# A change to a kernel

A Trainium2 kernel in raw Bass. Each change is traced through the code before it is run; then its result is given, and at the end why.

## The inputs

The reference program's inputs, by name, type and shape:

~~~text
x: float32 [8, 512, 256]
ctx_1024: float32 [8, 512, 256]
mask_Bx1xSxS2_ik1: int32 [8, 1, 512, 512]
L0_attn_ln_w: float32 [256]
L0_attn_ln_b: float32 [256]
L0_attn_in_proj_w: float32 [1288, 256]
L0_attn_conv_w: float32 [768, 4]
L0_attn_conv_b: float32 [768]
L0_attn_dt_bias: float32 [8]
L0_attn_A_log: float32 [8]
L0_attn_D: float32 [8]
L0_attn_norm_w: float32 [512]
L0_attn_out_proj_w: float32 [256, 512]
L0_xattn_adj: float32 [512, 512]
L0_xattn_Wq: float32 [256, 256]
L0_xattn_bq: float32 [256]
L0_xattn_Wk: float32 [256, 256]
L0_xattn_bk: float32 [256]
L0_xattn_Wv: float32 [256, 256]
L0_xattn_bv: float32 [256]
L0_xattn_Wo: float32 [256, 256]
L0_xattn_bo: float32 [256]
L0_ffn_tile_sigs: float32 [8, 32]
L0_ffn_W: float32 [8, 256, 256]
L0_ffn_b: float32 [8, 256]
~~~

## The kernel

This version passes the check below. Parts that the changes do not touch are left out, as marked.

~~~python
from contextlib import ExitStack
import numpy as np
import concourse.bass as bass
from concourse import mybir
F32 = mybir.dt.float32
F32R = mybir.dt.float32r
I32 = mybir.dt.int32
U32 = mybir.dt.uint32
ALU = mybir.AluOpType
ACT = mybir.ActivationFunctionType
AX = mybir.AxisListType
P = 128
B, S, E = 8, 512, 256
C = S // P
KE = E // P
DI, DS, NH, HD, DC = 512, 128, 8, 64, 4
KI = DI // P
CT = (DI + 2 * DS) // P
AH, AD = 16, 16
# ... lines 20 to 23 left out
UNITS = C * AH
GROUPS = C * G
HP = AH // 2
PRE = 3
RING = 4
# ... lines 29 to 32 left out
NT = 8
PD = 32
EPS = 1e-5
MASKED = -1e30
SEG = 32
# ... lines 38 to 49 stand in the diff
STAGES = {
    ("ln1",): {"dve": -1130, "pool": -1180}, ("ln2",): {"dve": -1070}, ("ln2r",): {"dve": -725, "pool": -695, "sp": -325},
    ("lnT",): {"pe": -1000, "act": -990}, ("dt1",): {"pe": -965, "act": -950, "dve": -935}, ("dtT",): {"pe": -950, "act": -965}, ("bc", 4): {"pe": -915, "act": -915},
    ("conv", 4): {"pool": -840}, ("bc", 5): {"pe": -865, "act": -855}, ("conv", 5): {"dve": -840}, ("bc", 0): {"pe": -830, "act": -840},
# ... lines 54 to 89 left out
FIRST = {
# ... lines 91 to 124 left out
    ("inter", 3): {"pe": -125, "dve": -88}, ("sdec", 3): {"pool": 420}, ("intra", 3): {"pe": -85, "dve": -36}, ("state", 3): {"pe": 450, "dve": 650},
    ("gate", 3): {"act": 152, "dve": -15}, ("gate2", 3): {"dve": 190, "pool": 250}, ("o", 3): {"pe": -70, "act": -36},
    ("x1", 3): {"pe": 200, "dve": 270, "pool": 404}, ("xq", 3): {"dve": 280, "pool": 740}, ("q1", 3): {"pe": 405, "act": 382},
    ("q2", 3): {"pe": 540, "act": 517}, ("qsplit", 3): {"dve": 835, "sp": 667}, ("qin", 3): {"sp": 915}, ("cwb",): {"dve": -1800},
# ... lines 129 to 136 stand in the diff
        todo = []
        for b in range(B):
            for stage, where in STAGES.items():
# ... lines 140 to 152 left out
S_BANKS = 3
# ... lines 154 to 164 left out
def build(nc, t):
    ctx = ExitStack()
    with ctx:
        def sb(name, shape, dt=F32):
            return ctx.enter_context(nc.sbuf_tensor(name, shape, dt))
        def sem(name):
# ... lines 171 to 184 stand in the diff
        lnw, lnb = sb("lnw", [P, KE]), sb("lnb", [P, KE])
        cw, cb = sb("cw", [P, CT, DC]), sb("cb", [P, CT])
        dtb, nega = sb("dtb", [P, C, NH]), sb("nega", [P, NH])
# ... lines 188 to 195 left out
        st, mv, ve, rs = sb("st", [P, C, 6]), sb("mv", [P, C, 2]), sb("ve", [P, C, 2]), sb("rs", [P, C, 2])
        xnr = sb("xnr", [P, 2, C, E])
# ... lines 198 to 207 stand in the diff
        L = sb("L", [P, NH, P])
# ... lines 209 to 215 stand in the diff
        tap = ygT
        state = sb("state", [P, NH, HD])
        sdec = state
        ss, se, rr = sb("ss", [P, 1]), sb("se", [P, 1]), sb("rr", [P, 1])
        st2, mv2, ve2, r2 = sb("st2", [P, 6]), sb("mv2", [P, 2]), sb("ve2", [P, 1]), sb("r2", [P, 1])
        kf = zt
        kp = sb("kp", [P, 2, KE, S], F32R)
        xqT, qf = sb("xqT", [P, KE, P]), sb("qf", [P, KE, P])
        qp = sb("qp", [P, 2, KE, P], F32R)
        vas = [sb(f"va_{i}", [P, C, AH, VW]) for i in range(2)]
        ams = [sb(f"am_{i}", [P, C, S]) for i in range(2)]
        q_st = sb("q_st", [P, 2, AH, P], F32R)
        k_st = sb("k_st", [P, HP, S], F32R)
        T = sb("T", [P, RING, S])
# ... lines 230 to 234 left out
        OnT = sb("OnT", [P, KE, P])
        row_of, expert_of = sb("row_of", [P, BLOCKS], I32), sb("expert_of", [P, BLOCKS], I32)
# ... lines 237 to 250 stand in the diff
        ps = [ctx.enter_context(nc.psum_tensor(f"ps{i}", [P, 512], F32)) for i in range(S_BANKS)]
        pt = [ctx.enter_context(nc.psum_tensor(f"pt{i}", [P, 512], F32)) for i in range(2)]
        po = ctx.enter_context(nc.psum_tensor("po", [P, 512], F32))
        ident_in, ln_in, w_in, consts, kv_in, more_consts = (sem(n) for n in ("ident_in", "ln_in", "w_in", "consts", "kv_in", "more_consts"))
        m_full = [sem(f"m_full{k}") for k in range(M_BANKS)]
        m_read = [sem(f"m_read{k}") for k in range(M_BANKS)]
        setup = {n: sem(f"setup_{n}") for n in ("act", "dve", "pool", "scaled", "pad", "zeros", "sums")}
        PER = dict(
            x_loaded=16, ctx_loaded=16, mask_loaded0=16, mask_loaded1=16, stats=C, mean_var=C, var_eps=2, rstd=1, normed=C, ln_x=C, residual=1,
            conv_pool=0, tap_product=0, conv_dve=0, tanh=CT, silu=CT, z_tanh=C, dt_step=12, dt_exp=1, dt_series=2, dt_ready=4, gram_masked=C, decay_mask=2 * C, L=2 * C,
# ... lines 261 to 264 left out
            pv=GROUPS, sums_out=C, sums_turned=C, recip=C, heads_normed=C,
            x2_out0=16 * 2, x2_out1=16 * 2)
        sems = {n: sem(n) for n in PER}
        def at(name, b, k):
            return max(b * PER[name] + k, 0)
# ... lines 270 to 273 left out
        def full(name, b):
            return m_full[tile(name, b) % M_BANKS]
        def read(name, b):
            return m_read[tile(name, b) % M_BANKS]
        def latest(names, b):
            return max((n for n in names if (n, b) in M_TILES), key=lambda n: M_TILES[n, b], default=names[0])
        def full_at(name, b):
            return tile(name, b) // M_BANKS + 1 if b >= 0 else 0
        def read_at(name, b):
            return full_at(name, b)
        def free_at(name, b):
# ... lines 285 to 293 stand in the diff
            rcol[_k] = rt[:, _n:_n + _w]
            _n += _w
        tmp = kp[:, :, :, :].rearrange("p o k s -> p (o k s)").bitcast(F32)
        pos_e, sig_e = tmp[0:PD, 0:S], tmp[0:PD, S:S + NT]
        LEFT, RIGHT, OH, ST = 0, 800, 960, 1000
# ... lines 299 to 316 left out
        def evac_by(u):
            return "evac_dve" if u % AH in EVAC_DVE else "evac_act"
        def evac_at(u):
            return u // AH * (len(EVAC_DVE) if u % AH in EVAC_DVE else AH - len(EVAC_DVE)) + sum(1 for w in range(u % AH + 1) if (w in EVAC_DVE) == (u % AH in EVAC_DVE))
# ... lines 321 to 329 left out
        with nc.allow_non_contiguous_dma("vectors of weights, once"), nc.Block() as block:
            @block.sync
            def _(sp):
# ... lines 333 to 357 left out
                def m(stg, b):
                    k = stg[0]
                    if k == "ln2r" and b + 1 < B:
                        sp.wait_ge(sems["normed"], at("normed", b, C))
# ... lines 362 to 364 left out
                        sp.wait_ge(sems["k_out"], at("k_out", b, 16 * 4))
# ... lines 366 to 369 left out
                        sp.wait_ge(sems["row_max"], at("row_max", b - 1, 0))
# ... lines 371 to 376 left out
                                sp.dma_start(k_d[b, hl, kt * P:(kt + 1) * P, :], kp[:, hl, kt, :].bitcast(F32)).then_inc(sems["k_out"], 16)
                    if stg == ("v", 1) and b + 1 < B:
                        last = latest([("k", 0), ("k", 1), ("v", 0), ("v", 1)], b)
# ... lines 380 to 388 left out
                    if k == "kin":
                        g = stg[1]
                        sp.wait_ge(sems["k_out"], at("k_out", b, 16 * 4))
# ... lines 392 to 397 left out
                        q_in(b, c)
# ... lines 399 to 412 stand in the diff
                    return pe.matmul(out, lhsT, rhs, start=first, stop=last)
# ... lines 414 to 429 left out
                        pe.wait_ge(sems["normed"], at("normed", b, C))
# ... lines 431 to 494 left out
                        pe.wait_ge(sems["silu"], at("silu", b, CT))
# ... lines 496 to 526 left out
                        pe.wait_ge(sems["y_gated"], at("y_gated", b, c + 1))
# ... lines 528 to 594 left out
                    pe.wait_ge(sems["row_max"], at("row_max", a, u + 1 - S_BANKS))
# ... lines 596 to 603 left out
                    ins.then_inc(sems["turned"], 1)
                def pv(a, n):
# ... lines 606 to 612 left out
                    for u in range(HG * n, HG * (n + 1)):
                        if u == HG * (n + 1) - 1 or evac_by(u) != evac_by(HG * (n + 1) - 1):
                            pe.wait_ge(sems[evac_by(u)], at(evac_by(u), a, evac_at(u)))
# ... lines 616 to 621 left out
                    ins.then_inc(sems["pv"], 1)
                def turn_out(a, qt):
                    pe.wait_ge(sems["sums_out"], at("sums_out", a, qt + 1))
# ... lines 625 to 630 stand in the diff
                        score(a, u)
                    b, v = divmod(s_ - LEAD - LAG, UNITS)
# ... lines 633 to 637 left out
                    if 0 <= a < B and v % HG == 0:
                        pv(a, v // HG)
                    a, v = divmod(s_ - LEAD - OUT - 1, UNITS)
                    if 0 <= a < B and v % AH == 0:
# ... lines 642 to 667 stand in the diff
                    act.dma_start(dst, src).then_inc(loaded, 16)
                def m(stg, b):
# ... lines 670 to 678 left out
                    if k == "lnT":
                        last = latest([("bc", i) for i in range(CT)] + [("z", c) for c in range(C)], b - 1)
                        act.wait_ge(full(last, b - 1), full_at(last, b - 1))
# ... lines 682 to 687 stand in the diff
                        act.copy(th[:, 0, 0:P], bank(("dtT",), b)[:, 0:P]).then_inc(read(("dtT",), b), 1)
                    if k == "dt1":
# ... lines 690 to 744 left out
                        act.wait_ge(sems["y_gated"], at("y_gated", b, c + 1))
                        act.activation(sq[:, :], yg[:, :, :].rearrange("p h d -> p (h d)"), ACT.Square, accum_out=ss[:, :]).then_inc(sems["sumsq"], 1)
# ... lines 747 to 779 left out
                def silu(b, mt):
                    act.wait_ge(sems[conv_by(mt, b)], taps_at(mt, b, DC))
                    act.wait_ge(sems["silu"], at("silu", b, mt_order(mt) - 1))
                    act.activation(th[:, mt_order(mt) % 2, :], xc[:, mt, :], ACT.Tanh).then_inc(sems["tanh"], 1)
                def evac(a, v):
                    n = v // HG
                    act.wait_ge(sems["turned"], at("turned", a, v + 1))
                    act.wait_ge(sems["pv"], at("pv", a, n - 1))
                    act.copy(PT[:, n % 2, v % HG, :, :].rearrange("p k i -> p (k i)"), pt[v % 2][:, :]).then_inc(sems["evac_act"], 1)
                def take_sums(a, qt):
# ... lines 790 to 795 stand in the diff
                for s_ in range(SLOTS):
                    a, u = divmod(s_ - LEAD, UNITS)
# ... lines 798 to 802 left out
                    a, v = divmod(s_ - LEAD - OUT, UNITS)
                    if 0 <= a < B and v % AH == 0:
# ... lines 805 to 825 stand in the diff
                    ins.then_inc(step["f_routed"], 1)
                    routed[0] += 1
# ... lines 828 to 839 left out
                product = bank(stg, b)
# ... lines 841 to 856 left out
                    then(dve.tensor_tensor(before, over(segs, [P, NT, NT], 1), rcol["before"].rearrange("p (a b) -> p a b", b=NT), ALU.mult))
# ... lines 858 to 888 left out
                    dve.tensor_copy(row_of[:, :], held).then_inc(step["f_rows"], 1)
            @block.vector
            def _(dve):
# ... lines 892 to 899 left out
                def m(stg, b):
# ... lines 901 to 925 left out
                            dve.bn_stats(st[:, c, :], x_in[:, c, :]).then_inc(sems["stats"], 1)
                        dve.wait_ge(sems["ln_x"], at("ln_x", b, 0))
                        for c in range(C):
                            dve.wait_ge(sems["stats"], at("stats", b, c + 1))
# ... lines 930 to 934 left out
                        dve.wait_ge(sems["rstd"], at("rstd", b, 1))
# ... lines 936 to 938 left out
                            dve.tensor_scalar(xn[:, c, :], x_in[:, c, :], mv[:, c, 0:1], rs[:, c, 1:2], ALU.subtract, ALU.mult).then_inc(sems["normed"], 1)
# ... lines 940 to 943 left out
                            dve.tensor_scalar(xr[:, c, :], x_in[:, c, :], mv[:, c, 0:1], rs[:, c, 0:1], ALU.subtract, ALU.mult).then_inc(sems["ln_x"], 1)
# ... lines 945 to 990 left out
                        dve.wait_ge(sems["y_gated"], at("y_gated", b, c))
# ... lines 992 to 997 left out
                            dve.wait_ge(sems["pv"], at("pv", b - 1, 0))
# ... lines 999 to 1017 left out
                        dve.tensor_tensor(Gm[:, :], bank(("gb", c), b)[:, 0:P], triu[:, :], ALU.mult).then_inc(sems["gram_masked"], 1)
                        dve.tensor_copy(Bt[:, :], bank(("gb", c), b)[:, P:2 * P]).then_inc(read(("gb", c), b), 1)
# ... lines 1020 to 1032 left out
                            dve.wait_ge(sems["y_gated"], at("y_gated", b, c))
# ... lines 1034 to 1036 left out
                            dve.tensor_tensor(ti[:, :, :], v3(bank(("inter", c), b)[:, :]), ecum[:, 0, c, :].rearrange("p (h o) -> p h o", o=1).broadcast_to([P, NH, HD]), ALU.mult).then_inc(read(("inter", c), b), 1)
# ... lines 1038 to 1043 left out
                            dve.wait_ge(sems["y_gated"], at("y_gated", b, 0))
# ... lines 1045 to 1047 left out
                        dve.tensor_tensor(ti[:, :, :], v3(bank(("intra", c), b)[:, :]), src[:, :, :], ALU.add).then_inc(read(("intra", c), b), 1)
# ... lines 1049 to 1053 left out
                                dve.tensor_tensor(state[:, :, :], v3(bank(("state", c), b)[:, :]), sdec[:, :, :], ALU.add).then_inc(read(("state", c), b), 1)
                            else:
                                dve.wait_ge(full(("inter", C - 1), b - 1), full_at(("inter", C - 1), b - 1))
                                dve.tensor_copy(state[:, :, :], v3(bank(("state", c), b)[:, :])).then_inc(read(("state", c), b), 1)
                    if k == "gate":
                        c = stg[1]
                        dve.wait_ge(sems["sumsq"], at("sumsq", b, c))
# ... lines 1061 to 1066 left out
                        dve.tensor_tensor(yg[:, :, :], ti[:, :, :], zs[:, :].rearrange("p (h d) -> p h d", d=HD), ALU.mult).then_inc(sems["y_gated"], 1)
# ... lines 1068 to 1070 left out
                        dve.wait_ge(sems["sumsq"], at("sumsq", b, c + 1))
# ... lines 1072 to 1095 left out
                    if k == "ksplit":
                        dve.wait_ge(sems["k_out"], at("k_out", b, 0))
# ... lines 1098 to 1100 left out
                        for ct in range(KE):
                            dve.wait_ge(sems["k_high"], at("k_high", b, ct + 1))
                            dve.tensor_tensor(kp[:, 1, ct, :], kf[:, ct, :], kp[:, 0, ct, :].bitcast(F32), ALU.subtract).then_inc(sems["k_low"], 1)
                    if k == "qsplit":
                        c = stg[1]
                        dve.wait_ge(sems["q_out"], at("q_out", b, 16 * 4 * c))
                        dve.wait_ge(sems["q_biased"], at("q_biased", b, c + 1))
                        dve.wait_ge(read(("q", c), b), read_at(("q", c), b))
# ... lines 1109 to 1119 stand in the diff
                    dve.wait_ge(full(last, b - 1), full_at(last, b - 1))
                    dve.wait_ge(read(("bc", mt), b), read_at(("bc", mt), b))
                    dve.tensor_scalar(xc[:, mt, :], src[:, 0:S], cw[:, mt, 0:1], cb[:, mt:mt + 1], ALU.mult, ALU.add).then_inc(sems["conv_dve"], 1)
                    for j in range(1, DC):
                        dve.wait_ge(sems["conv_dve"], taps_at(mt, b, j))
                        dve.scalar_tensor_tensor(xc[:, mt, :], src[:, j:j + S], cw[:, mt, j:j + 1], xc[:, mt, :], ALU.mult, ALU.add).then_inc(sems["conv_dve"], 1)
                def silu(b, mt):
                    i = mt_order(mt)
                    dve.wait_ge(sems["tanh"], at("tanh", b, i + 1))
                    dve.scalar_tensor_tensor(xc[:, mt, :], th[:, i % 2, :], 1.0, xc[:, mt, :], ALU.add, ALU.mult).then_inc(sems["silu"], 1)
# ... lines 1130 to 1133 left out
                    dve.wait_ge(sems["turned"], at("turned", a, u + 1 - RING))
                    dve.wait_ge(sems["score"], at("score", a, u + 1))
                    dve.tensor_tensor_reduce(T[:, u % RING, :], ps[(a * UNITS + u) % S_BANKS][:, :], ams[a % 2][:, qt, :], -1.0, 3e38, ALU.add, ALU.min, nmx[:, u % RING:u % RING + 1]).then_inc(sems["row_max"], 1)
                def evac(a, v):
                    n = v // HG
                    dve.wait_ge(sems["turned"], at("turned", a, v + 1))
                    dve.wait_ge(sems["pv"], at("pv", a, n - 1))
# ... lines 1141 to 1152 left out
                for s_ in range(SLOTS):
# ... lines 1154 to 1159 left out
                    a, v = divmod(s_ - LEAD - OUT - 2, UNITS)
                    if 0 <= a < B and v % AH == 0:
# ... lines 1162 to 1196 stand in the diff
                    pool.memset(vas[i][:, :, :, :], 0.0).then_inc(setup["pool"], 1)
                    pool.wait_ge(setup["pool"], 2 * i + 1)
                    pool.memset(vas[i][:, :, :, AD:AD + 1], 1.0).then_inc(setup["pool"], 1)
                def conv(b, mt):
# ... lines 1201 to 1203 left out
                    last = latest([("gb", C - 1), ("xt", C - 1), ("inter", C - 1)], b - 1)
                    pool.wait_ge(full(last, b - 1), full_at(last, b - 1))
                    pool.wait_ge(full(("out", C - 1), b - 1), full_at(("out", C - 1), b - 1))
                    pool.wait_ge(read(("bc", mt), b), read_at(("bc", mt), b))
                    pool.tensor_scalar(xc[:, mt, :], src[:, 0:S], cw[:, mt, 0:1], cb[:, mt:mt + 1], ALU.mult, ALU.add).then_inc(sems["conv_pool"], 1)
                    for j in range(1, DC):
                        pool.wait_ge(sems["conv_pool"], DC * n + j if j > 1 else DC * n)
                        pool.tensor_scalar(tap[:, :, :].rearrange("p k i -> p (k i)"), src[:, j:j + S], cw[:, mt, j:j + 1], 0.0, ALU.mult, ALU.add).then_inc(sems["tap_product"], 1)
                        pool.wait_ge(sems["conv_pool"], DC * n + j)
                        pool.wait_ge(sems["tap_product"], (DC - 1) * n + j)
                        pool.tensor_tensor(xc[:, mt, :], xc[:, mt, :], tap[:, :, :].rearrange("p k i -> p (k i)"), ALU.add).then_inc(sems["conv_pool"], 1)
                def m(stg, b):
# ... lines 1216 to 1220 left out
                        pool.tensor_tensor(rs[:, :, :].rearrange("p c k -> p (c k)"), ve[:, :, :].rearrange("p c k -> p (c k)"), nhalf[:, 0:2 * C], ALU.pow).then_inc(sems["rstd"], 1)
                    if k == "ln2r":
                        pool.wait_ge(sems["ln_x"], at("ln_x", b, C))
# ... lines 1224 to 1242 left out
                            pool.wait_ge(sems["y_gated"], at("y_gated", b, c))
# ... lines 1244 to 1265 left out
                    if k == "gate2":
                        c = stg[1]
                        if c:
                            pool.wait_ge(read(("out", c - 1), b), read_at(("out", c - 1), b))
                        else:
                            pool.wait_ge(read(("out", C - 1), b - 1), read_at(("out", C - 1), b - 1))
                        pool.wait_ge(sems["meansq"], at("meansq", b, c + 1))
                        pool.tensor_tensor(rr[:, :], se[:, :], nhalf[:, 0:1], ALU.pow).then_inc(sems["gate_rstd"], 1)
                    if k == "x1":
                        c = stg[1]
# ... lines 1276 to 1323 stand in the diff
    ang = np.arange(S, dtype=np.float32)[:, None] * div
    pe = np.zeros((S, PD), np.float32)
    pe[:, 0::2], pe[:, 1::2] = np.sin(ang), np.cos(ang)
    return pe
def _route_table():
    p, t_ = np.arange(P), np.arange(NT)
    rows = dict(slot=np.arange(P), first=NT - t_, seg_at=SEG * np.arange(S // SEG), seg=np.arange(SEGS), before=(t_[None, :] < t_[:, None]).reshape(-1),
# ... lines 1331 to 1333 left out
def _arrays(x, ctx_1024, mask_Bx1xSxS2_ik1, **w):
# ... lines 1335 to 1339 left out
    return dict(
# ... lines 1341 to 1343 left out
        wz=lay(ip[:DI].T), wxbc=lay(ip[DI:DI + CT * P].T), wdt=lay(ip[DI + CT * P:].T),
# ... lines 1345 to 1349 left out
        w_f=lay(n["ffn_W"].transpose(2, 0, 1)), b_f=lay(n["ffn_b"]), sigs=lay(n["ffn_tile_sigs"].T), pe=lay(_positions().T), rt=_route_table(),
        ident=np.eye(P, dtype=np.float32), triu=(row <= col).astype(np.float32), stril=(row > col).astype(np.float32),
# ... lines 1352 to 1362 left out
~~~

## The check

Each version is built for the chip and then run in the instruction-level simulator with its race detector on. The run must end, and the outputs must be finite and agree with the reference within bounds. A version can fail by a data race, a semaphore race, a deadlock, NaN or inf, wrong values, a read of memory that it has not written, or a refusal by the build. The simulator fills memory that was never written with NaN and refuses most reads of bytes that still belong to an earlier tile.

## Change 1, to the kernel above

~~~diff
--- before.py
+++ after.py
@@ -38,12 +38,23 @@
 SEGS = S // SEG + NT
 BLOCKS = SEGS * SEG // P
 PAIRS = BLOCKS * B // 2
-BUFS = 5
 ROW = B * E
+LAST = B - 1
+AHEAD = 4
+PAIR = [(k, n) for k in range(AHEAD) for n in range(B // 2 - 1)] + [(k, B // 2 - 1) for k in range(AHEAD)] + [(k, n) for k in range(AHEAD, BLOCKS) for n in range(B // 2)]
+ROWS = [[(k, j) for j in range(B - 1)] for k in range(AHEAD)] + [[(k, B - 1) for k in range(AHEAD)]] + [[(k, j) for j in range(B)] for k in range(AHEAD, BLOCKS)]
+SUMMED = [max(i for i, (kk, n) in enumerate(PAIR) if kk == k) + 1 for k in range(BLOCKS)]
+STATS_IN = 3
+PLACED_IN = 2
+STATS_AT = [(g, (2 * n, 2 * n + 1)) for g in range(STATS_IN, AHEAD) for n in range(B // 2)] + [(None, None)] * 2 + [(AHEAD, range(AHEAD))] + [
+    (g, (2 * n, 2 * n + 1)) for g in range(AHEAD + 1, BLOCKS + 1) for n in range(B // 2)]
+def rows_of(i):
+    k, n = PAIR[i]
+    return k + 1 if k >= AHEAD else AHEAD if n == B // 2 - 1 else k
 RT = dict(slot=P, first=NT, seg_at=S // SEG, seg=SEGS, before=NT * NT, block_at=BLOCKS - 1, blk=BLOCKS, blk_slot=BLOCKS, pos1=C)
 CONV_ORDER = (4, 5, 0, 1, 2, 3)
 ROUTE_B = B - 2
-ONCE = {"cwb": 0, "prep": 0, "rload": ROUTE_B, "r0": ROUTE_B, "r1": ROUTE_B, "r2": ROUTE_B, "r3": ROUTE_B}
+ONCE = {"cwb": 0, "prep": 0, "rload": ROUTE_B, "r0": ROUTE_B, "r1": ROUTE_B, "r2": ROUTE_B, "r3": ROUTE_B, **{k: LAST for k in ("fw", "fb", "fg", "fs", "fr", "fl")}}
 def conv_split(b):
     return ((4, 1), (5, 0, 2, 3)) if b == 0 else ((4, 0, 2, 3), (5, 1))
 TICKS = 20
@@ -129,8 +140,20 @@
     ("prep",): {"dve": -1639}, ("rload",): {"sp": 775}, ("r0",): {"act": -2570}, ("r1",): {"pe": -2260, "dve": -1430}, ("r2",): {"pe": 1685, "dve": -45},
     ("r3",): {"pe": 200, "dve": -1425},
 }
+STAGES.update({("fw",): {"sp": 880}, ("fb",): {"pool": 600}})
+STAGES.update({("fg", k): {"pool": tick} for k, tick in enumerate((700, 820, 740, 780))})
+STAGES.update({("fs", k, n): {"dve": 980 + 80 * k + 20 * n} for k in range(STATS_IN) for n in range(B // 2)})
+STAGES.update({("fr", k): {"pool": 1045 + 80 * k} for k in range(STATS_IN)})
+STAGES.update({("fl", k, j): {"act": (1000, 1120)[k] + 20 * j} for k in range(PLACED_IN) for j in range(P // SEG)})
 LEAD = 96
 SLOTS = LEAD + B * UNITS + 16
+F_AT = SLOTS - 13
+F_PACE = 3
+def pairs_at(s_, ahead):
+    i, r = divmod(s_ - F_AT + ahead, F_PACE)
+    return [i] * (r == 0 and 0 <= i < PAIRS)
+def pairs_left(ahead):
+    return range((SLOTS - 1 - F_AT + ahead) // F_PACE + 1, PAIRS)
 def schedule():
     when = {e: [[] for _ in range(SLOTS)] for e in ("sp", "pe", "act", "dve", "pool")}
     for e in when:
@@ -171,14 +194,16 @@
             return ctx.enter_context(nc.semaphore(name))
         q_d = nc.dram_tensor("q_d", (B, C, 2, E, P), F32, kind="Internal").ap()
         k_d = nc.dram_tensor("k_d", (B, 2, E, S), F32, kind="Internal").ap()
-        x2_d = nc.dram_tensor("x2_d", (S, ROW), F32, kind="Internal").ap()
+        x2_early = nc.dram_tensor("x2_early", (S, LAST * E), F32, kind="Internal").ap()
+        x2_late = nc.dram_tensor("x2_late", (S, E), F32, kind="Internal").ap()
         ident = sb("ident", [P, P])
         triu = sb("triu", [P, P])
         stril = sb("stril", [P, P], F32R)
         ones = sb("ones", [P, P])
         nhalf = sb("nhalf", [P, 8])
-        wxbc = sb("wxbc", [P, KE, CT * P])
-        wz = sb("wz", [P, KE, DI])
+        proj = sb("proj", [P, KE * CT * P + KE * DI + PRE * (DC - 1 + S)])
+        wxbc = proj[:, 0:KE * CT * P].rearrange("p (k n) -> p k n", k=KE)
+        wz = proj[:, KE * CT * P:KE * CT * P + KE * DI].rearrange("p (k n) -> p k n", k=KE)
         wdt = sb("wdt", [P, KE, P // C])
         wout = sb("wout", [P, KI, E])
         wq, wk, wv, wo = (sb(n, [P, KE, E]) for n in ("wq", "wk", "wv", "wo"))
@@ -198,10 +223,11 @@
         xn, xr = xnr[:, 0, :, :], xnr[:, 1, :, :]
         x1, xq = sb("x1", [P, C, E]), xr
         xnT = sb("xnT", [P, KE, S])
-        pre = sb("pre", [P, PRE, DC - 1 + S])
+        pre = proj[:, KE * CT * P + KE * DI:].rearrange("p (n s) -> p n s", n=PRE)
         xc = sb("xc", [P, CT, S])
-        th, sq = sb("th", [P, 2, S]), sb("sq", [P, DI])
-        zt, zs = sb("zt", [P, 2, DI]), sb("zs", [P, DI])
+        tsz = sb("tsz", [P, 2 * S + 2 * DI])
+        th, sq, zs = tsz[:, 0:2 * S].rearrange("p (n s) -> p n s", n=2), tsz[:, 2 * S:2 * S + DI], tsz[:, 2 * S + DI:]
+        zt = sb("zt", [P, 2, DI])
         dts = sb("dts", [P, 8, C, NH])
         dt, dA = sb("dt", [P, C, NH]), sb("dA", [P, C, NH])
         ecum = sb("ecum", [P, 2, C, NH])
@@ -209,7 +235,8 @@
         dmask = sb("dmask", [P, 2, NH, P], F32R)
         dA2 = sb("dA2", [P, 2, C, NH], F32R)
         Gm, Bt = sb("Gm", [P, P]), sb("Bt", [P, DS])
-        xt, xdt, xw = (sb(n, [P, NH, HD]) for n in ("xt", "xdt", "xw"))
+        x3 = sb("x3", [P, 3, NH, HD])
+        xt, xdt, xw = x3[:, 0, :, :], x3[:, 1, :, :], x3[:, 2, :, :]
         xD = xt
         ti, yg = sb("ti", [P, NH, HD]), sb("yg", [P, NH, HD])
         ygT = sb("ygT", [P, KI, P])
@@ -237,14 +264,15 @@
         seg_expert = sb("seg_expert", [1, SEGS], I32)
         flat = PT[:, :, :, :, :].rearrange("p o h k i -> p (o h k i)")
         rt = kp[:, :, :, :].rearrange("p o k s -> p (o k s)").bitcast(F32)[:, 528:528 + sum(RT.values())]
-        w_f = flat[:, 0:KE * NT * E].rearrange("p (k t e) -> p k t e", k=KE, t=NT)
+        w_f = proj[:, 0:KE * NT * E].rearrange("p (k t e) -> p k t e", k=KE, t=NT)
         x_f = [kp[:, :, :, :].rearrange("p o k s -> p (o k s)").bitcast(F32), xnr[:, :, :, :].rearrange("p o c e -> p (o c e)"),
                xc[:, :, :].rearrange("p c s -> p (c s)")[:, 0:ROW], xio[:, :, :].rearrange("p i n -> p (i n)"),
-               T[:, :, :].rearrange("p r s -> p (r s)")]
-        seg_w = [ap[:, :, :].rearrange("p c s -> p (c s)").rearrange("p (j k e) -> p j k e", j=P // SEG, k=KE) for ap in ams]
-        b_f = pre[:, :, :].rearrange("p n s -> p (n s)")[:, 0:BLOCKS * E].rearrange("p (k e) -> p k e", e=E)
+               flat[:, 0:ROW], flat[:, ROW:2 * ROW]]
+        seg_w = [ap.rearrange("p (j k e) -> p j k e", j=P // SEG, k=KE) for ap in (
+            ams[0][:, :, :].rearrange("p c s -> p (c s)"), tsz[:, :], ams[1][:, :, :].rearrange("p c s -> p (c s)"), T[:, :, :].rearrange("p r s -> p (r s)"))]
+        b_f = x3[:, :, :, :].rearrange("p o h d -> p (o h d)")[:, 0:BLOCKS * E].rearrange("p (k e) -> p k e", e=E)
         n_f, t_f = zt, xnT
-        small = ti[:, :, :].rearrange("p h d -> p (h d)").rearrange("p (b n) -> p b n", b=2)
+        small = ti[:, :, :].rearrange("p h d -> p (h d)")[:, 0:10 * B * BLOCKS].rearrange("p (b n) -> p b n", b=BLOCKS)
         st_f, mv_f = small[:, :, 0:6 * B], small[:, :, 6 * B:8 * B]
         ve_f, r_f = small[:, :, 8 * B:9 * B], small[:, :, 9 * B:10 * B]
         pm = [ctx.enter_context(nc.psum_tensor(f"pm{i}", [P, 512], F32)) for i in range(M_BANKS)]
@@ -285,9 +313,9 @@
             return tile(name, b) // M_BANKS
         step = {n: sem(n) for n in (
             "f_signs", "f_routed", "f_onehot", "f_tables", "f_rows", "f_w", "f_placed", "f_b",
-            "f_stats", "f_mean_var", "f_var_eps", "f_rstd", "f_normed", "f_turned", "f_copied", "f_product", "f_sum", "f_biased")}
-        f_in = [sem(f"f_in{i}") for i in range(BUFS)]
-        f_out = [sem(f"f_out{i}") for i in range(BUFS)]
+            "f_stats", "f_mean_var", "f_var_eps", "f_rstd", "f_normed", "f_turned", "f_copied", "f_product", "f_sum", "f_biased", "f_x2_late", "f_out")}
+        f_in = [sem(f"f_in{k}") for k in range(BLOCKS)]
+        f_in_late = [sem(f"f_in_late{k}") for k in range(BLOCKS)]
         route_loads = sem("route_loads")
         rcol, _n = {}, 0
         for _k, _w in RT.items():
@@ -399,14 +427,20 @@
                     if k == "op":
                         q = stg[1]
                         sp.wait_ge(read(stg, b), read_at(stg, b))
-                        sp.dma_start(x2_d[q * P:(q + 1) * P, b * E:(b + 1) * E], x1[:, q, :]).then_inc(sems[f"x2_out{q % 2}"], 16)
+                        if b < LAST:
+                            sp.dma_start(x2_early[q * P:(q + 1) * P, b * E:(b + 1) * E], x1[:, q, :]).then_inc(sems[f"x2_out{q % 2}"], 16)
+                        else:
+                            sp.dma_start(x2_late[q * P:(q + 1) * P, :], x1[:, q, :]).then_inc(step["f_x2_late"], 16)
+                    if k == "fw":
+                        last = latest([("bc", i) for i in range(CT)] + [("z", c) for c in range(C)], b)
+                        sp.wait_ge(full(last, b), full_at(last, b))
+                        sp.wait_ge(sems["conv_dve"], DC * sum(len(conv_split(i)[1]) for i in range(B)))
+                        sp.wait_ge(sems["conv_pool"], DC * sum(len(conv_split(i)[0]) for i in range(B)))
+                        sp.dma_start(w_f, t["w_f"].rearrange("(k p) t e -> p k t e", p=P)).then_inc(step["f_w"], 16)
                 for s_ in range(SLOTS):
                     for stg, b in WHEN["sp"][s_]:
                         m(stg, b)
-                sp.wait_ge(sems["pv"], at("pv", B, 0))
-                sp.dma_start(w_f, t["w_f"].rearrange("(k p) t e -> p k t e", p=P)).then_inc(step["f_w"], 16)
-                for i in range(BUFS):
-                    sp.wait_ge(f_out[i], 16 * len(range(i, BLOCKS, BUFS)))
+                sp.wait_ge(step["f_out"], 16 * BLOCKS)
             @block.tensor
             def _(pe):
                 def mm(out, lhsT, rhs, first, last):
@@ -625,6 +659,30 @@
                     for g in range(G):
                         ins = pe.transpose(po[:, g * P:(g + 1) * P], OTs[:, g * P:(g + 1) * P], ident[:, :])
                     ins.then_inc(sems["sums_turned"], 1)
+                def pair(i):
+                    pe.wait_ge(step["f_normed"], 2 * (i + 1))
+                    pe.wait_ge(step["f_copied"], max(0, i - 1))
+                    if i < 2:
+                        pe.wait_ge(sems[evac_by(UNITS - 2 + i)], at(evac_by(UNITS - 2 + i), LAST, evac_at(UNITS - 2 + i)))
+                    for q in range(2 * KE):
+                        ins = pe.transpose(pt[i % 2][:, q * P:(q + 1) * P], n_f[:, i % 2, q * P:(q + 1) * P], ident[:, :])
+                    ins.then_inc(step["f_turned"], 1)
+                    if i:
+                        product(i - 1)
+                def product(i):
+                    pe.wait_ge(step["f_placed"], P // SEG * (PAIR[i][0] + 1))
+                    pe.wait_ge(step["f_copied"], i + 1)
+                    pe.wait_ge(step["f_sum"], max(0, i - 1))
+                    if i < 2:
+                        pe.wait_ge(sems["row_max"], at("row_max", B, 0))
+                    for h in range(2):
+                        for kt in range(KE):
+                            for j in range(P // SEG):
+                                ins = pe.matmul(ps[i % 2][SEG * j:SEG * (j + 1), h * E:(h + 1) * E],
+                                                t_f[:, i % 2, (h * KE + kt) * P + SEG * j:(h * KE + kt) * P + SEG * (j + 1)],
+                                                seg_w[PAIR[i][0] % AHEAD][:, j, kt, :],
+                                                start=(kt == 0), stop=(kt == KE - 1), tile_position=(0, SEG * j), skip_group_check=True)
+                    ins.then_inc(step["f_product"], 1)
                 for s_ in range(SLOTS):
                     a, u = divmod(s_ - LEAD, UNITS)
                     if 0 <= a < B and u % 2 == 0:
@@ -642,26 +700,11 @@
                         turn_out(a, v // AH)
                     for stg, b in WHEN["pe"][s_]:
                         m(stg, b)
-                for m_ in range(PAIRS + 1):
-                    if m_ < PAIRS:
-                        pe.wait_ge(step["f_normed"], 2 * (m_ + 1))
-                        pe.wait_ge(step["f_copied"], max(0, m_ - 1))
-                        for q in range(2 * KE):
-                            ins = pe.transpose(pt[m_ % 2][:, q * P:(q + 1) * P], n_f[:, m_ % 2, q * P:(q + 1) * P], ident[:, :])
-                        ins.then_inc(step["f_turned"], 1)
-                    if m_:
-                        w = m_ - 1
-                        pe.wait_ge(step["f_placed"], P // SEG * (w // (B // 2) + 1))
-                        pe.wait_ge(step["f_copied"], w + 1)
-                        pe.wait_ge(step["f_sum"], max(0, w - 1))
-                        for h in range(2):
-                            for kt in range(KE):
-                                for j in range(P // SEG):
-                                    ins = pe.matmul(ps[w % 2][SEG * j:SEG * (j + 1), h * E:(h + 1) * E],
-                                                    t_f[:, w % 2, (h * KE + kt) * P + SEG * j:(h * KE + kt) * P + SEG * (j + 1)],
-                                                    seg_w[w // (B // 2) % 2][:, j, kt, :],
-                                                    start=(kt == 0), stop=(kt == KE - 1), tile_position=(0, SEG * j), skip_group_check=True)
-                        ins.then_inc(step["f_product"], 1)
+                    for i in pairs_at(s_, 0):
+                        pair(i)
+                for i in pairs_left(0):
+                    pair(i)
+                product(PAIRS - 1)
             @block.scalar
             def _(act):
                 for (dst, src), loaded in act_loads:
@@ -682,6 +725,8 @@
                         for kt in range(KE):
                             act.wait_ge(full(("lnT", kt), b), full_at(("lnT", kt), b))
                             act.activation(xnT[:, kt, :], bank(("lnT", kt), b)[:, :], ACT.Identity, bias=lnb[:, kt:kt + 1], scale=lnw[:, kt:kt + 1]).then_inc(read(("lnT", kt), b), 1)
+                    if k == "fl":
+                        place(stg[1], stg[2])
                     if k == "dtT":
                         act.wait_ge(sems["silu"], at("silu", b, 0))
                         act.wait_ge(full(("dtT",), b), full_at(("dtT",), b))
@@ -790,6 +835,30 @@
                     act.wait_ge(sems["pv"], at("pv", a, G * (qt + 1)))
                     act.wait_ge(sems["sums_turned"], at("sums_turned", a, qt))
                     act.copy(OTs[:, :], po[:, :]).then_inc(sems["sums_out"], 1)
+                def place(k, j):
+                    if j == 0 and k == 0:
+                        act.wait_ge(step["f_rows"], 1)
+                        act.wait_ge(step["f_w"], 16)
+                        act.wait_ge(sems["row_max"], at("row_max", LAST, 0))
+                    if j == 0 and k == 1:
+                        act.wait_ge(sems["sumsq"], at("sumsq", B, 0))
+                        act.wait_ge(sems["y_gated"], at("y_gated", B, 0))
+                        act.wait_ge(sems["silu"], at("silu", B, 0))
+                    if j == 0 and k == 2:
+                        act.wait_ge(sems["row_max"], at("row_max", B, 0))
+                    if j == 0 and k == 3:
+                        act.wait_ge(sems["turned"], at("turned", B, 0))
+                    if j == 0 and k >= AHEAD:
+                        act.wait_ge(step["f_product"], SUMMED[k - AHEAD])
+                    expert = act.value_load(seg_expert[0:1, P // SEG * k + j:P // SEG * k + j + 1], min_val=0, max_val=NT - 1)
+                    act.copy(seg_w[k % AHEAD][:, j, :, :], w_f[:, :, bass.ds(expert, 1), :].rearrange("p k o e -> p k (o e)")).then_inc(step["f_placed"], 1)
+                def copy_pair(i):
+                    act.wait_ge(step["f_turned"], i + 1)
+                    act.wait_ge(step["f_product"], max(0, i - 1))
+                    act.copy(t_f[:, i % 2, :], pt[i % 2][:, :]).then_inc(step["f_copied"], 1)
+                    k, j = divmod(i, P // SEG)
+                    if PLACED_IN + k < BLOCKS:
+                        place(PLACED_IN + k, j)
                 def exp(a, u):
                     act.wait_ge(sems["row_max"], at("row_max", a, u + 1))
                     act.activation(T[:, u % RING, :], T[:, u % RING, :], ACT.Exp, bias=nmx[:, u % RING:u % RING + 1], scale=-1.0).then_inc(sems["probs"], 1)
@@ -805,21 +874,10 @@
                         take_sums(a, v // AH)
                     for stg, b in WHEN["act"][s_]:
                         m(stg, b)
-                def place(k):
-                    act.wait_ge(step["f_product"], B // 2 * max(0, k - 1))
-                    for j in range(P // SEG):
-                        expert = act.value_load(seg_expert[0:1, P // SEG * k + j:P // SEG * k + j + 1], min_val=0, max_val=NT - 1)
-                        act.copy(seg_w[k % 2][:, j, :, :], w_f[:, :, bass.ds(expert, 1), :].rearrange("p k o e -> p k (o e)")).then_inc(step["f_placed"], 1)
-                act.wait_ge(step["f_rows"], 1)
-                act.wait_ge(step["f_w"], 16)
-                place(0)
-                place(1)
-                for m_ in range(PAIRS):
-                    if m_ % (B // 2) == 2 and 1 < m_ // (B // 2) + 1 < BLOCKS:
-                        place(m_ // (B // 2) + 1)
-                    act.wait_ge(step["f_turned"], m_ + 1)
-                    act.wait_ge(step["f_product"], max(0, m_ - 1))
-                    act.copy(t_f[:, m_ % 2, :], pt[m_ % 2][:, :]).then_inc(step["f_copied"], 1)
+                    for i in pairs_at(s_, -1):
+                        copy_pair(i)
+                for i in pairs_left(-1):
+                    copy_pair(i)
             routed = [0]
             def route(dve, stg, b):
                 def then(ins):
@@ -1109,11 +1167,53 @@
                         dve.tensor_copy(qp[:, 0, :, :], qf[:, :, :]).then_inc(sems["q_high"], 1)
                         dve.wait_ge(sems["q_high"], at("q_high", b, c + 1))
                         dve.tensor_tensor(qp[:, 1, :, :], qf[:, :, :], qp[:, 0, :, :].bitcast(F32), ALU.subtract).then_inc(sems["q_low"], 1)
+                    if k == "fs":
+                        stats(stg[1], (2 * stg[2], 2 * stg[2] + 1))
                     if k == "op":
                         q = stg[1]
                         dve.wait_ge(full(stg, b), full_at(stg, b))
                         dve.wait_ge(sems["x1_bias"], at("x1_bias", b, q + 1))
                         dve.tensor_tensor(x1[:, q, :], bank(stg, b)[:, 0:E], x1[:, q, :], ALU.add).then_inc(read(stg, b), 1)
+                def stats(g, rows):
+                    done = sum(len(ROWS[i]) for i in range(g))
+                    for o, (k, j) in enumerate(ROWS[g]):
+                        if o in rows:
+                            if g != AHEAD and j == 0:
+                                dve.wait_ge(f_in[k], 16)
+                            if j == B - 1:
+                                dve.wait_ge(f_in_late[k], 16)
+                            dve.bn_stats(st_f[:, k, 6 * j:6 * (j + 1)], x_f[k][:, j * E:(j + 1) * E]).then_inc(step["f_stats"], 1)
+                    for o, (k, j) in enumerate(ROWS[g]):
+                        if o in rows:
+                            dve.wait_ge(step["f_stats"], done + o + 1)
+                            dve.bn_aggr(mv_f[:, k, 2 * j:2 * j + 2], st_f[:, k, 6 * j:6 * (j + 1)]).then_inc(step["f_mean_var"], 1)
+                    if len(ROWS[g]) - 1 in rows:
+                        dve.wait_ge(step["f_mean_var"], done + len(ROWS[g]))
+                        var = mv_f[:, :, :].rearrange("p b (j o) -> p b j o", o=2)[:, :, :, 1:2]
+                        ve = ve_f[:, :, :].rearrange("p b (j o) -> p b j o", o=1)
+                        if g == AHEAD:
+                            dve.tensor_scalar(ve[:, 0:AHEAD, B - 1, :], var[:, 0:AHEAD, B - 1, :], EPS, None, ALU.add).then_inc(step["f_var_eps"], 1)
+                        else:
+                            k, w = ROWS[g][0][0], len(ROWS[g])
+                            dve.tensor_scalar(ve[:, k, 0:w, :], var[:, k, 0:w, :], EPS, None, ALU.add).then_inc(step["f_var_eps"], 1)
+                def normalise(i):
+                    k, n = PAIR[i]
+                    dve.wait_ge(step["f_rstd"], rows_of(i) + 1)
+                    dve.wait_ge(step["f_turned"], max(0, i - 1))
+                    for j in (2 * n, 2 * n + 1):
+                        dve.tensor_scalar(n_f[:, i % 2, j % 2 * E:(j % 2 + 1) * E], x_f[k][:, j * E:(j + 1) * E], mv_f[:, k, 2 * j:2 * j + 1], r_f[:, k, j:j + 1],
+                                          ALU.subtract, ALU.mult).then_inc(step["f_normed"], 1)
+                    g, part = (STATS_AT[i] if i < len(STATS_AT) else (None, None))
+                    if g is not None:
+                        stats(g, part)
+                    if i >= 2:
+                        add_product(i - 2)
+                def add_product(i):
+                    k, n = PAIR[i]
+                    dve.wait_ge(step["f_biased"], i + 1)
+                    dve.wait_ge(step["f_product"], i + 1)
+                    two = x_f[k][:, 2 * n * E:2 * (n + 1) * E]
+                    dve.tensor_tensor(two, ps[i % 2][:, :], two, ALU.add).then_inc(step["f_sum"], 1)
                 def conv(b, mt):
                     src = pre[:, mt_order(mt) % PRE, :]
                     last = latest([("gb", C - 1), ("xt", C - 1), ("inter", C - 1)], b - 1)
@@ -1162,35 +1262,12 @@
                         norm_heads(a, v // AH)
                     for stg, b in WHEN["dve"][s_]:
                         m(stg, b)
-                def stats(k, rows):
-                    if rows[0] == 0:
-                        dve.wait_ge(f_in[k % BUFS], 16 * (k // BUFS + 1))
-                        dve.wait_ge(step["f_normed"], B * max(0, k - 1))
-                    for j in rows:
-                        dve.bn_stats(st_f[:, k % 2, 6 * j:6 * (j + 1)], x_f[k % BUFS][:, j * E:(j + 1) * E]).then_inc(step["f_stats"], 1)
-                    for j in rows:
-                        dve.wait_ge(step["f_stats"], B * k + j + 1)
-                        dve.bn_aggr(mv_f[:, k % 2, 2 * j:2 * j + 2], st_f[:, k % 2, 6 * j:6 * (j + 1)]).then_inc(step["f_mean_var"], 1)
-                    if rows[-1] == B - 1:
-                        dve.wait_ge(step["f_mean_var"], B * (k + 1))
-                        dve.tensor_scalar(ve_f[:, k % 2, :].rearrange("p (j o) -> p j o", o=1), mv_f[:, k % 2, :].rearrange("p (j o) -> p j o", o=2)[:, :, 1:2], EPS, None, ALU.add).then_inc(step["f_var_eps"], 1)
-                stats(0, range(B))
-                for m_ in range(PAIRS + 2):
-                    k, n = m_ // (B // 2), m_ % (B // 2)
-                    if m_ < PAIRS:
-                        dve.wait_ge(step["f_rstd"], k + 1)
-                        dve.wait_ge(step["f_turned"], max(0, m_ - 1))
-                        for j in (2 * n, 2 * n + 1):
-                            dve.tensor_scalar(n_f[:, m_ % 2, j % 2 * E:(j % 2 + 1) * E], x_f[k % BUFS][:, j * E:(j + 1) * E], mv_f[:, k % 2, 2 * j:2 * j + 1], r_f[:, k % 2, j:j + 1],
-                                              ALU.subtract, ALU.mult).then_inc(step["f_normed"], 1)
-                        if k + 1 < BLOCKS:
-                            stats(k + 1, (2 * n, 2 * n + 1))
-                    if m_ >= 2:
-                        w = m_ - 2
-                        dve.wait_ge(step["f_biased"], w + 1)
-                        dve.wait_ge(step["f_product"], w + 1)
-                        two = x_f[w // (B // 2) % BUFS][:, w % (B // 2) * 2 * E:(w % (B // 2) + 1) * 2 * E]
-                        dve.tensor_tensor(two, ps[w % 2][:, :], two, ALU.add).then_inc(step["f_sum"], 1)
+                    for i in pairs_at(s_, 1):
+                        normalise(i)
+                for i in pairs_left(1):
+                    normalise(i)
+                for i in (PAIRS - 2, PAIRS - 1):
+                    add_product(i)
             @block.gpsimd
             def _(pool):
                 for i in range(2):
@@ -1276,48 +1353,77 @@
                         pool.wait_ge(sems["query_normed"], at("query_normed", b, c))
                         pool.wait_ge(sems["var_eps2"], at("var_eps2", b, c + 1))
                         pool.tensor_tensor(r2[:, :], ve2[:, :], nhalf[:, 0:1], ALU.pow).then_inc(sems["rstd2"], 1)
+                    if k == "fg":
+                        k = stg[1]
+                        if k == 0:
+                            pool.wait_ge(step["f_rows"], 1)
+                            for i in range(2):
+                                pool.wait_ge(sems[f"x2_out{i}"], at(f"x2_out{i}", LAST, 0))
+                            pool.wait_ge(sems["k_out"], at("k_out", b + 1, 0))
+                        if k == 1:
+                            pool.wait_ge(full(("xqT", C - 1), b), full_at(("xqT", C - 1), b))
+                        if k == 2:
+                            last = latest([("gb", C - 1), ("xt", C - 1), ("inter", C - 1)], b)
+                            pool.wait_ge(full(last, b), full_at(last, b))
+                        if k == 3:
+                            last = latest([("k", 0), ("k", 1), ("v", 0), ("v", 1)], b)
+                            pool.wait_ge(full(last, b), full_at(last, b))
+                            pool.wait_ge(sems["normed"], at("normed", b, C))
+                            pool.wait_ge(sems["ln_x"], at("ln_x", b, C))
+                        early(k)
+                    if k == "fb":
+                        pool.wait_ge(read(("intra", C - 1), b), read_at(("intra", C - 1), b))
+                        pool.wait_ge(full(("state", C - 2), b), full_at(("state", C - 2), b))
+                        for i in range(BLOCKS):
+                            pool.indirect_dma_start(b_f[:, i, :], None, t["b_f"], bass.IndirectOffsetOnAxis(expert_of[:, i:i + 1].bitcast(U32), 0),
+                                                    bounds_check=NT - 1, oob_is_err=False).then_inc(step["f_b"], 16)
+                    if k == "fr":
+                        rstd(stg[1])
                     if k == "xq":
                         c = stg[1]
                         pool.wait_ge(sems["query_normed"], at("query_normed", b, c + 1))
                         pool.tensor_tensor(x1[:, c, :], x1[:, c, :], bob[:, :], ALU.add).then_inc(sems["x1_bias"], 1)
+                def early(k):
+                    pool.indirect_dma_start(x_f[k][:, 0:LAST * E], None, x2_early, bass.IndirectOffsetOnAxis(row_of[:, k:k + 1].bitcast(U32), 0),
+                                            bounds_check=S - 1, oob_is_err=False).then_inc(f_in[k], 16)
+                def rstd(g):
+                    pool.wait_ge(step["f_var_eps"], g + 1)
+                    if g == AHEAD:
+                        pool.tensor_tensor(r_f[:, 0:AHEAD, B - 1:B], ve_f[:, 0:AHEAD, B - 1:B], nhalf[:, 0:AHEAD].rearrange("p (k o) -> p k o", o=1), ALU.pow).then_inc(step["f_rstd"], 1)
+                    else:
+                        k, w = ROWS[g][0][0], len(ROWS[g])
+                        pool.tensor_tensor(r_f[:, k, 0:w], ve_f[:, k, 0:w], nhalf[:, 0:w], ALU.pow).then_inc(step["f_rstd"], 1)
                 for s_ in range(SLOTS):
                     for stg, b in WHEN["pool"][s_]:
                         m(stg, b)
-                def gather(k):
-                    pool.indirect_dma_start(x_f[k % BUFS], None, x2_d, bass.IndirectOffsetOnAxis(row_of[:, k:k + 1].bitcast(U32), 0),
-                                            bounds_check=S - 1, oob_is_err=False).then_inc(f_in[k % BUFS], 16)
-                pool.wait_ge(step["f_rows"], 1)
-                pool.wait_ge(sems["conv_dve"], DC * sum(len(conv_split(b)[1]) for b in range(B)))
-                pool.wait_ge(sems["conv_pool"], DC * sum(len(conv_split(b)[0]) for b in range(B)))
-                for k in range(BLOCKS):
-                    pool.indirect_dma_start(b_f[:, k, :], None, t["b_f"], bass.IndirectOffsetOnAxis(expert_of[:, k:k + 1].bitcast(U32), 0),
-                                            bounds_check=NT - 1, oob_is_err=False).then_inc(step["f_b"], 16)
-                pool.wait_ge(sems["x2_out0"], at("x2_out0", B, 0))
-                pool.wait_ge(sems["x2_out1"], at("x2_out1", B, 0))
-                for k in range(BUFS):
-                    gather(k)
+                def late(k):
+                    pool.indirect_dma_start(x_f[k][:, LAST * E:ROW], None, x2_late, bass.IndirectOffsetOnAxis(row_of[:, k:k + 1].bitcast(U32), 0),
+                                            bounds_check=S - 1, oob_is_err=False).then_inc(f_in_late[k], 16)
+                def bias(i):
+                    k, n = PAIR[i]
+                    pool.wait_ge(step["f_normed"], 2 * (i + 1))
+                    rows = x_f[k][:, 2 * n * E:2 * (n + 1) * E].rearrange("p (b e) -> p b e", e=E)
+                    pool.tensor_tensor(rows, rows, b_f[:, k, :].rearrange("p (o e) -> p o e", o=1).broadcast_to([P, 2, E]), ALU.add).then_inc(step["f_biased"], 1)
+                def scatter(k):
+                    pool.wait_ge(step["f_sum"], SUMMED[k])
+                    pool.indirect_dma_start(t["out"], bass.IndirectOffsetOnAxis(row_of[:, k:k + 1].bitcast(U32), 0), x_f[k], None,
+                                            bounds_check=S - 1, oob_is_err=False).then_inc(step["f_out"], 16)
                 pool.wait_ge(step["f_b"], 16 * BLOCKS)
-                def rstd(k):
-                    pool.wait_ge(step["f_var_eps"], k + 1)
-                    pool.tensor_tensor(r_f[:, k % 2, :], ve_f[:, k % 2, :], nhalf[:, 0:B], ALU.pow).then_inc(step["f_rstd"], 1)
-                def scatter(k):
-                    pool.wait_ge(step["f_sum"], B // 2 * (k + 1))
-                    pool.indirect_dma_start(t["out"], bass.IndirectOffsetOnAxis(row_of[:, k:k + 1].bitcast(U32), 0), x_f[k % BUFS], None,
-                                            bounds_check=S - 1, oob_is_err=False).then_inc(f_out[k % BUFS], 16)
-                rstd(0)
-                for m_ in range(PAIRS):
-                    k, n = m_ // (B // 2), m_ % (B // 2)
-                    pool.wait_ge(step["f_normed"], 2 * (m_ + 1))
-                    rows = x_f[k % BUFS][:, 2 * n * E:2 * (n + 1) * E].rearrange("p (b e) -> p b e", e=E)
-                    pool.tensor_tensor(rows, rows, b_f[:, k, :].rearrange("p (o e) -> p o e", o=1).broadcast_to([P, 2, E]), ALU.add).then_inc(step["f_biased"], 1)
-                    if n == 1 and k:
-                        scatter(k - 1)
-                    if n == 3:
-                        if k + 1 < BLOCKS:
-                            rstd(k + 1)
-                        if k and k - 1 + BUFS < BLOCKS:
-                            pool.wait_ge(f_out[(k - 1) % BUFS], 16 * ((k - 1) // BUFS + 1))
-                            gather(k - 1 + BUFS)
+                for i in range(PAIRS):
+                    if i == 1:
+                        pool.wait_ge(sems["pv"], at("pv", B, 0))
+                        for k in range(AHEAD, BLOCKS):
+                            early(k)
+                    if i == 3:
+                        pool.wait_ge(step["f_x2_late"], 16 * C)
+                        for k in range(BLOCKS):
+                            late(k)
+                    bias(i)
+                    if i < len(STATS_AT) and STATS_AT[i][0] is not None and len(ROWS[STATS_AT[i][0]]) - 1 in STATS_AT[i][1]:
+                        rstd(STATS_AT[i][0])
+                    for k in range(BLOCKS):
+                        if SUMMED[k] + 1 == i:
+                            scatter(k)
                 scatter(BLOCKS - 1)
 def _positions():
     div = np.exp(np.arange(0, PD, 2, dtype=np.float32) * np.float32(-np.log(10000.0) / PD))
~~~

### Trace

1. Hunks in order.
- Constants: `BUFS` goes. `AHEAD = 4`, `PAIR`, `ROWS`, `SUMMED`, `STATS_AT`, `PLACED_IN = 2` and new `ONCE` stages at batch 7 arrive.
- Stages and pacing: `fw, fb, fg, fs, fr, fl` get ticks; `F_AT`, `F_PACE`, `pairs_at`, `pairs_left`.
- Buffers: `x2_d` splits into `x2_early` and `x2_late`. `wxbc, wz, pre` become views of `proj`; `th, sq, zs` of `tsz`; `xt, xdt, xw` of `x3`. `w_f`, `x_f`, `seg_w` (now four) and `b_f` move; `small` stays in `ti` and is split by `BLOCKS`.
- Semaphores: `f_in`, `f_in_late` per block; `f_out`, `f_x2_late` single.
- SP: split stores, `fw` load, final wait.
- PE: `pair`, `product` on `pt` and `ps`.
- ACT: `place`, `copy_pair`.
- DVE: `stats`, `normalise`, `add_product`.
- Pool: `early`, `late`, `fb`, `rstd`, `bias`, `scatter`.

2. The constants. SEGS = 16 + 8 = 24, BLOCKS = 24*32/128 = 6, PAIRS = 24. `PAIR` holds block 0 n 0..2 at i = 0..2, block 1 at 3..5, block 2 at 6..8, block 3 at 9..11. Then (0,3), (1,3), (2,3), (3,3) sit at 12..15, block 4 at 16..19 and block 5 at 20..23. So `SUMMED` = [13, 14, 15, 16, 20, 24].

3. Sizes of the views. `proj` is 1536 + 1024 + 3*515 = 4105 floats and `w_f` takes 2*8*256 = 4096. `tsz` is 2048, equal to one `seg_w` of 4*2*256. `x3` is 1536 = 6*256 for `b_f`. `small` is 10*8*6 = 480 of the 512 in `ti`. All fit. SBUF growth is small, since these are mergers of existing tensors.

4. `fw` overwrites the projection weights and `pre`. It waits for the latest `bc`/`z` product of batch 7. The Trainium skill's TensorE page says matmuls complete in program order, so all earlier reads of `wxbc` and `wz` are over. `pre` is read only by the convs, and the `conv_dve` and `conv_pool` totals cover those. Closed by those three waits.

5. Does `fb` read `expert_of` too early? It is at tick 600, before `fg` 0 at 700, which holds `wait_ge(step["f_rows"], 1)`. `fb` waits on `read(("intra", 3), 7)`, a DVE increment of batch 7, while routing is DVE work at batch 6. The ordinary r-stage ticks are left out, as is the write of `expert_of`, so this rests on DVE program order and remains a possible weakness, not a shown fault.

6. Gathers. `early(0)` waits for both `x2_out` totals through batch 6, for `f_rows`, and for all `k_out`, so the reads of `kp` have finished. `late` waits `f_x2_late` at 16*4 = 64, which is the sum of four stores. The last column range 1792:2048 is disjoint from the early range. The blocks in `flat` wait for the last `pv`. Closed for the printed users.

7. Pacing. F_AT = 624 - 13 = 611. PE takes i = 0..4 at slots 611, 614, 617, 620, 623, then `pairs_left(0)` = 5..23. ACT takes 0..3 at 612, 615, 618, 621, then 4..23. DVE takes 0..4 at 610, 613, 616, 619, 622, then 5..23. Every i occurs once per engine. LAG and the evacuation offsets are left out, so whether pair 0 follows the transposes of units 62 and 63 on PE cannot be read here.

8. Statistics. Group 3 is made at i = 0..3 and needed at i = 9. Group 4 is made at i = 6 and needed at 12. Group 5 is made at 7..10 and needed at 16; group 6 at 11..14 and needed at 20. `normalise(6)` needs `f_in_late`, which Pool issues at i = 3 after bias(2). bias(2) needs only `f_normed` at 6. `f_x2_late` needs DVE `op` stages inside the slot loop, and DVE in that loop reaches at most `add_product(2)`, needing `f_biased` at 3, before Pool's wait. No cycle here.

9. ACT placement, first trips. `fl` places blocks 0 and 1, so `f_placed` = 8. `copy_pair(0)`..`copy_pair(3)` each copy, then `divmod(i, 4)` gives k = 0 and `place(2, j)`. Trips 4..7 place block 3. Product 6 (block 2) needs `f_placed` at 12, met after trip 3. Product 9 (block 3) needs 16, met after trip 7.

10. Middle trip i = 8. After its copy `f_copied` = 9. `divmod(8, 4)` = (2, 0), and `PLACED_IN + 2` = 4 < 6, so `place(4, 0)` runs. It executes `act.wait_ge(step["f_product"], SUMMED[k - AHEAD])`, which is `SUMMED[0]` = 13. Can PE reach 13 products while ACT sits there?

11. PE from that point. `pair(9)` needs `f_copied` at 8; it transposes, then `product(8)` needs `f_copied` at 9, which holds, so `f_product` = 9. `pair(10)` needs `f_copied` at 9, transposes, and enters `product(9)`, which executes `pe.wait_ge(step["f_copied"], i + 1)` = 10. The tenth increment belongs to `copy_pair(9)`, behind ACT's wait for 13. The thirteenth product is `product(12)`, which itself needs `f_copied` at 13.

12. Is another source of either increment present? `f_product` is incremented only at the end of `product`, once each; `f_copied` only in `copy_pair`. ACT's queue is strict FIFO, so a later copy cannot pass the blocked wait. PE stays at `f_product` = 9 and ACT waits for 13. DVE follows: `normalise(12)` waits for `f_turned` at 11, but only `pair(0)`..`pair(10)` ran, giving 11, so it passes. Its tail `add_product(10)` needs `f_product` at 11 and blocks. Pool then stops, SP never sees `f_out` at 96. The cycle depends on no timing.

13. Remaining places. `product(i)` with i < 2 waits for all `row_max` before using `ps[0]` and `ps[1]`; the PE row tiles are all row 0, with column tiles at 32j, and `f_sum` orders reuse. Scatter of block 0 would be at i = 14, beyond the stall. `bias` and `add_product` on the same rows are ordered by `f_biased`.

14. Weighing. The unprinted `expert_of` ordering is only possible. The ACT wait for 13 products at copy 8, against PE's need for the tenth copy, is certain on every schedule that reaches it: moving block 0's last pair to index 12 pushed its release past the point where block 4 is placed. The forecast is a hang, ACT and PE waiting on each other.

Verdict before the run: it deadlocks (chance of passing: 3 in 100).

### Result

The version deadlocked.

~~~text
DeadlockException: Deadlock detected!
simulate(): machine quiescent with 10 timeline(s) still parked — deadlock:
  Core 0: PE waits for ACT, ACT waits for PE.
  Core 0: PE is stuck at I-11021 (EventSemaphore, just before kernel.py:681): f_copied (Sem200) is 9 and must be >= 10. ACT I-15258 (TensorCopy, kernel.py:858) would add 1, but comes 6 instructions after I-15241, where ACT is stuck; 14 more instructions would add to it.
  Core 0: ACT is stuck at I-15241 (TensorLoad, kernel.py:853): f_product (Sem201) is 9 and must be >= 13. PE I-11037 (Matmult, kernel.py:681) would add 1, but comes 16 instructions after I-11021, where PE is stuck; 14 more instructions would add to it.
  Core 0: DVE is stuck at I-20624 (TensorTensor, kernel.py:1216): f_product (Sem201) is 9 and must be >= 10. PE I-11037 (Matmult, kernel.py:681) would add 1, but comes 16 instructions after I-11021, where PE is stuck; 14 more instructions would add to it.
  Core 0: SP is stuck at I-22263 (UnconditionalBranch, just after kernel.py:433): f_out (Sem205) is 0 and must be >= 96. PL I-22224 (DMACopy, kernel.py:1409) would add 16, but comes 5 instructions after I-22214, where PL is stuck; 5 more instructions would
~~~

## Trying a fix

Steps 10 to 12 found it: PE's f_copied 9 against 10, ACT's f_product 9 against 13. `place(5, 0)` at copy 12 repeats it, wanting 14 where 13 are possible. Repair: start block 4 at copy 12, block 5 at copy 16, keeping the buffer guards.

~~~diff
--- before.py
+++ after.py
@@ -858,6 +858,9 @@
                     act.copy(t_f[:, i % 2, :], pt[i % 2][:, :]).then_inc(step["f_copied"], 1)
                     k, j = divmod(i, P // SEG)
-                    if PLACED_IN + k < BLOCKS:
+                    if PLACED_IN + k < AHEAD:
                         place(PLACED_IN + k, j)
+                    k, j = divmod(i + 1 - SUMMED[0], P // SEG)
+                    if 0 <= k < BLOCKS - AHEAD:
+                        place(AHEAD + k, j)
                 def exp(a, u):
                     act.wait_ge(sems["row_max"], at("row_max", a, u + 1))
~~~

After copy 12, product 12 can run and supply the 13 that block 4 awaits; block 5 at copy 16 needs only 14. Copies 15 and 19 complete `f_placed` at 20 and 24, before products 16 and 20 need them. Blocks 2 and 3 stay put. The remaining risk lies in the late gathers, scatters and values that the stall hid; their printed waits form no other cycle. Chance of passing: 85 in 100.

The patched version passed the check.

The pass confirms that all 24 pairs finish with block 4 filled from copy 12 and block 5 from copy 16; the patched version was not run on a chip. This cures the fault and gives up four copies of lead for each of blocks 4 and 5. The forecast is false that the stall hid the "late gathers": Pool issues them before `bias(3)`, and `normalise(6)` and `normalise(10)` had waited on `f_in_late` for blocks 0 to 4.

## Why change 1 failed

The rule comes from the code: once copy i is out, `product(i)` is the last that PE can finish, so a placement there may wait for no more than i + 1 products.

The old kernel kept that margin: from k = 2 on, its `place(k)` ran before copy 4(k - 1) + 2 and waited for 4(k - 1) products, two fewer than PE could finish by then.

A chip would hang too: the cycle is in the semaphore waits, and the Trainium skill's TensorE page gives ScalarE a strict FIFO queue and completes matmuls in program order.

The trace in hindsight. The forecast was right. Steps 10 and 11 decided it, with the exact counts.

Step 12 is false on DVE: "`normalise(12)` waits for `f_turned` at 11 ... so it passes. Its tail `add_product(10)` needs `f_product` at 11". DVE stops one trip earlier: the tail of `normalise(11)` is `add_product(9)`, which needs 10, as the message says, and `normalise(12)` is not reached.

Steps 5 and 7 left doubts resting on unprinted lines. The deadlock settles the one in step 7: PE had reached `product(9)`, so `pair(0)` and `pair(1)` had passed their waits for the evacuations of units 62 and 63, and each `evac` first waits for `turned` from PE's transposes of its unit. Those transposes therefore stand earlier in PE's program than the pair that reuses their bank. On step 5, the patched version keeps that order unchanged and passed the check, which is not a run on a chip. The trace did not name the second cycle, block 5's at copy 12; the try named and mended it, and no run showed it alone.

To carry over. When work is reordered so that a buffer's last use moves later, recompute at each refill how far the consumer can get on what the waiting engine has already released, and compare it with the count the refill waits for.
